# A change to a kernel

A Trainium2 kernel in raw Bass for eight cores. Each change is traced through the code before it is run; then its result is given, and at the end why.

## The inputs

From the reference program:

~~~python
kernel_name = 'mk_macaron_d1_jaxref_2048_83812c'
def setup_inputs(seed: int = 0):
    np.random.seed(seed)
    _w = jnp.asarray
    def _L0_attn_setup():
        import jax, jax.numpy as jnp
        import numpy as np
        import math
        HIDDEN = 2048
        NUM_HEADS = 16
        NUM_KV_HEADS = 4
        HEAD_DIM = 128
        GROUPS = NUM_HEADS // NUM_KV_HEADS
        BATCH = 1
        SEQ = 4096
        THETA = 10000.0
        def _rope(x):
            seq = x.shape[2]
            freqs = 1.0 / THETA ** (jnp.arange(0, HEAD_DIM, 2, dtype=jnp.float32) / HEAD_DIM)
            angles = jnp.arange(seq, dtype=jnp.float32)[:, None] * freqs[None, :]
            cos = jnp.cos(angles)[None, None]
            sin = jnp.sin(angles)[None, None]
            x1 = x[..., 0::2]
            x2 = x[..., 1::2]
            rot = jnp.stack([x1 * cos - x2 * sin, x1 * sin + x2 * cos], axis=-1)
            return rot.reshape(x.shape)
        key = jax.random.key(seed)
        kx, kq, kk, kv, ko = jax.random.split(key, 5)
        scale = 0.02
        x = jax.random.normal(kx, (BATCH, SEQ, HIDDEN), dtype=jnp.float32)
        Wq = jax.random.normal(kq, (NUM_HEADS * HEAD_DIM, HIDDEN), dtype=jnp.float32) * scale
        Wk = jax.random.normal(kk, (NUM_KV_HEADS * HEAD_DIM, HIDDEN), dtype=jnp.float32) * scale
        Wv = jax.random.normal(kv, (NUM_KV_HEADS * HEAD_DIM, HIDDEN), dtype=jnp.float32) * scale
        Wo = jax.random.normal(ko, (HIDDEN, NUM_HEADS * HEAD_DIM), dtype=jnp.float32) * scale
        return {'x': x, 'Wq': Wq, 'Wk': Wk, 'Wv': Wv, 'Wo': Wo}
    _L0_attn_in = _L0_attn_setup()
    def _L0_ffn_setup():
        import jax, jax.numpy as jnp
        import numpy as np
        EPS = 1e-08
        def _quantize(w):
            gamma = jnp.mean(jnp.abs(w))
            return jnp.clip(jnp.round(w / (gamma + EPS)), -1.0, 1.0)
        def _bitlinear(x, w):
            return jnp.matmul(x, _quantize(w).T)
        key = jax.random.key(seed)
        k1, k2, k3, k4 = jax.random.split(key, 4)
        d, h = (2048, 5632)
        x = jax.random.normal(k1, (4, 2048, d), dtype=jnp.float32)
        w1 = jax.random.normal(k2, (h, d), dtype=jnp.float32)
        w2 = jax.random.normal(k3, (h, d), dtype=jnp.float32)
        w3 = jax.random.normal(k4, (d, h), dtype=jnp.float32)
        return {'x': x, 'w1': w1, 'w2': w2, 'w3': w3}
    _L0_ffn_in = _L0_ffn_setup()
    _d = {
        "L0_attn_x": _L0_attn_in["x"],
        "L0_attn_Wq": _L0_attn_in["Wq"],
        "L0_attn_Wk": _L0_attn_in["Wk"],
        "L0_attn_Wv": _L0_attn_in["Wv"],
        "L0_attn_Wo": _L0_attn_in["Wo"],
        "L0_ffn_w1": _L0_ffn_in["w1"],
        "L0_ffn_w2": _L0_ffn_in["w2"],
        "L0_ffn_w3": _L0_ffn_in["w3"],
    }
    _x0 = _d["L0_attn_x"]
    _d["L0_attn_x"] = jax.random.normal(jax.random.fold_in(jax.random.key(seed), 1), (8, 2048, 2048), dtype=_x0.dtype)
    del _x0
    return _d
~~~

## The kernel

This version passes the check below. Parts that the changes do not touch are left out, as marked.

~~~python
import math
import numpy as np
import ml_dtypes
from collections import namedtuple
import concourse.bass as bass
import concourse.mybir as mybir
from concourse.bass_utils import run_bass_kernel_spmd
F32 = mybir.dt.float32
BF16 = mybir.dt.bfloat16
F8 = mybir.dt.float8e4
F16 = mybir.dt.float16
AF = mybir.ActivationFunctionType
# ... lines 13 to 15 left out
P = 128
NEG = 1.0e30
NCORES = 8
S, D, F, HD, NKV = 2048, 2048, 5632, 128, 4
THETA = 1e4
TT = 512
# ... lines 22 to 25 left out
FC = F // P
# ... lines 27 to 29 left out
TSUB = TT // P
NW = F * D
INVSQ = 1.0 / math.sqrt(HD)
FG = FC // 4
NSTEP = NTT * NH * TSUB
NSLOT = NSTEP + 4 + D // 512 * TSUB
LN2, LN3 = 16, 32
# ... lines 37 to 40 left out
NB = NTT // 2
# ... lines 42 to 44 left out
Job = namedtuple("Job", "kind m i slot load")
Up = namedtuple("Up", "bs bs3 wu wum wc wcm us u2 u3 ud sg pair0 s_wu s_wc s_tc s_fu s_fa s_fv")
def ws_jobs():
    pts = {}
    def add(key, kind, m, i, load=True):
        pts.setdefault(key, []).append((kind, m, i, load))
    for i in list(range(9, FC)) + list(range(9)):
        add(("G", 0, 0), "g", 0, i)
    for i in range(4):
        add(("G", 0, 1), "q", 0, i, False)
    g2, g3, q3 = list(range(6, FC)) + list(range(6)), list(range(FC)), list(range(FC))
    for g in range(FG):
        for tt in range(NB):
            for k in range(2):
                i = (g + 1) * 4 + 2 * tt + k
                if g < FG - 1:
                    add(("A", g, tt), "q", 0, i, i >= 9)
                elif tt == 1:
                    add(("A", g, tt), "q", 1, 2 * k, False)
                    add(("A", g, tt), "q", 1, 2 * k + 1, False)
            for _ in range(3 if g < 2 and tt == 0 else 2):
                if g2 and (g, tt) < (FG - 1, 1):
                    add(("A", g, tt), "g", 1, g2.pop(0))
    for g in range(FG):
        for tt in range(NB):
            for k in range(2):
                i = (g + 1) * 4 + 2 * tt + k
                if g < FG - 1:
                    add(("B", g, tt), "q", 1, i, i >= 6)
            if g < 10 and g % 5 < 4 and tt == 1 or g == FG - 1:
                add(("B", g, tt), "g", 2, g3.pop(0))
    for i in range(7):
        for _ in range(5):
            if g3:
                add(("U", i, 0), "g", 2, g3.pop(0))
    for i in range(9, 21):
        for _ in range(2 if i % 3 == 2 else 3):
            add(("U", i, 0), "q", 2, q3.pop(0))
    for p in range(3):
        for fg in range(0, 8, 2):
            add(("C", p, fg), "q", 2, q3.pop(0))
    cast = [(n, r) for n, c in (("wk", KC), ("wv", KC), ("wq", DC), ("wo", DC)) for r in range(c)]
    for p in range(4, 4 * NTT):
        for fg in range(0, FG, 3):
            if cast:
                n, r = cast.pop(0)
                add(("C", p, fg), "c", n, r)
    assert not (g2 or g3 or q3 or cast)
    out, nxt, held = {}, 0, {}
# ... lines 94 to 100 stand in the diff
                nxt += 1
                held[slot] = (m, i)
            else:
                slot = [s for s in held if held[s] == (m, i)][0]
            out.setdefault(key, []).append(Job(kind, m, i, slot, load))
    return out
def attention_slots():
    slots = {}
    def put(n, *item):
        slots.setdefault(n, []).append(item)
    def project(items, first, step):
        for i, it in enumerate(items):
            n = int(first + i * step)
            put(n, *it)
            if it[0] in "KQ":
                put(n + 1, "T", *it)
    def kvq(t):
        return ([("V", t, u) for u in range(TSUB)] + [("K", t, k) for k in range(KC)]
                + [("Q", t, h) for h in range(NH)])
    def norm(n, L):
# ... lines 121 to 142 stand in the diff
            for u in range(TSUB):
                norm(s0 + 4 + 5 * u, LN3 + u)
                norm(s0 + 40 + 6 * u, LN3 + TSUB + u)
            project(o, s0 + 5, 2.5)
    for u in range(TSUB):
        put(NSTEP + 5 + 2 * u, "B", u)
    put(NSTEP + 15, "S", 0)
    for db in range(NDB):
        for u in range(TSUB):
            put(NSTEP + 4 + db * TSUB + u, "O", NTT - 1, db, u)
    return slots
def build_program():
    nc = bass.Bass("TRN2", target_bir_lowering=False)
    def dram_in(name, shape, dt=F32):
        return nc.dram_tensor(name, shape, dt, kind="ExternalInput").ap()
# ... lines 158 to 168 left out
    y_out = nc.dram_tensor("y", [S, D], F32, kind="ExternalOutput").ap()
    X4 = x_in.rearrange("(b p) d -> p b d", p=P)
    Y4 = y_out.rearrange("(b p) d -> p b d", p=P)
    r1d = nc.dram_tensor("R1", [S, D], F32).ap()
    r2d = nc.dram_tensor("R2", [S, D], F32).ap()
    R14 = r1d.rearrange("(b p) d -> p b d", p=P)
    R24 = r2d.rearrange("(b p) d -> p b d", p=P)
    def dram_tmp(name, shape, dt):
        return nc.dram_tensor(name, shape, dt).ap()
    wqd = [dram_tmp("Qw%d" % (m + 1), [FC, P, D], F8) for m in range(3)]
# ... lines 179 to 186 left out
    def at(name, kb, cols, dt):
        return nc.alloc_sbuf_tensor_at(name, [P, cols], dt, offset=OFF0 + int(kb * KB))
    HT = at("HT", 0, DC * S // 2, BF16)
    XIN = [at("XIN%d" % i, kb, D, F32) for i, kb in enumerate((32, 40, 48, 56))]
    HB = [at("HB%d" % i, 64 + 4 * i, D, BF16) for i in range(2)]
    XN1 = at("XN1", 148, D, F32)
    HN1 = [at("HN1_%d" % i, 156 + 4 * i, D, BF16) for i in range(2)]
    BS1 = {k: at("BS1" + k, kb, 8 * TT, F16) for k, kb in
           {"11": 32, "21": 40, "T1": 48, "T2": 56, "T4": 64, "T3": 72, "22": 80}.items()}
    HIDST = [at("HIDST%d" % i, 182 + 4 * i, 4 * TT, BF16) for i in range(4)]
    XR = [at("XR%d" % i, 64 + 8 * i, 4 * 512, F32) for i in range(3)]
    WS = ([at("WS%d" % i, 88 + 8 * i, D, F32) for i in range(5)]
          + [at("WS%d" % (5 + i), 132 + 8 * i, D, F32) for i in range(4)])
# ... lines 200 to 205 stand in the diff
    GP = at("GP", 198, 3 * FC, F32)
    G3 = at("G3", 199, 4, F32)
# ... lines 208 to 213 stand in the diff
    AV = at("AV", 32, T128 * KVD, BF16)
    AQO = [at("AQO%d" % i, 48 + 16 * i, NH * TT, BF16) for i in range(2)]
    PT = at("PT", 80, T128 * TT, BF16)
    SSB = [at("SSB%d" % i, 96 + 8 * i, S, F32) for i in range(2)]
    PP = [at("PP%d" % i, 112 + 4 * i, S, BF16) for i in range(3)]
    ROPE = at("ROPE", 124, 2 * TT, F32)
    KST = [at("KST%d" % i, 128 + i, TT, BF16) for i in range(2)]
    SC1 = [at("SC1_%d" % i, 130 + 2 * i, TT, F32) for i in range(2)]
    SC2 = [at("SC2_%d" % i, 134 + 2 * i, TT, F32) for i in range(2)]
    RES = [at("RES%d" % i, 138 + 8 * i, 4 * 512, F32) for i in range(2)]
    WA = [at("WA%d" % i, kb, D, BF16) for i, kb in enumerate((156, 160, 182, 186, 164, 168, 172, 176))]
    BS = {k: at("BS" + k, kb, 8 * TT, F16) for k, kb in
          {"11": 0, "21": 8, "T1": 16, "T2": 24, "T4": 32, "T3": 48, "22": 56}.items()}
    HF = [at("HF%d" % i, 64 + 2 * i if i < 16 else 128 + 2 * (i - 16) if i < 28 else 172 + 2 * (i - 28), 2 * TT, F16)
          for i in range(FC)]
    W3R = [at("W3R%d" % i, kb, D, F8) for i, kb in enumerate((40, 42, 44, 46, 152, 204))]
    YR = [at("YR%d" % i, kb, 4 * 512, F32) for i, kb in enumerate((96, 162, 104))]
    XN2 = at("XN2", 154, D, F32)
# ... lines 232 to 240 left out
    thr = at("thr", c0 + 1.4375, 8, F32)
# ... lines 242 to 258 left out
    jobs = ws_jobs()
    def up_buffers(half, bs, wu, wc, temps, sg, pair0):
        def temp(name, k):
            return [at("%s%s_%d" % (half, name, w), temps + 4 * k + 2 * w, TT, F32) for w in range(2)]
        wu_ = [at("%sWU%d" % (half, i), kb, 4 * D, F8) for i, kb in enumerate(wu)]
        wc_ = [at("%sWC%d" % (half, i), kb, 4 * D, F8) for i, kb in enumerate(wc)]
        return Up(bs=bs, bs3={k: a.rearrange("p (k t) -> p k t", k=8) for k, a in bs.items()},
# ... lines 266 to 269 left out
                  s_wu=sems(half + "s_upload", 2), s_wc=sem(half + "s_upsums"), s_tc=sem(half + "s_xsums"),
                  s_fu=sem(half + "s_product"), s_fa=sem(half + "s_up_act"), s_fv=sem(half + "s_up_dve"))
    def jobs_at(ph, a, b):
        return jobs.get((ph, a, b), [])
    flat = [j for js in jobs.values() for j in js]
    nth, load_no, before = {}, {}, {}
    cnt, slot_loads, in_slot = {"g": 0, "q": 0, "c": 0}, [0] * 9, [None] * 9
    for j in flat:
        cnt[j.kind] += 1
        nth[j] = cnt[j.kind]
        before[j] = in_slot[j.slot]
        in_slot[j.slot] = j
        if j.load:
            slot_loads[j.slot] += 1
        load_no[j] = slot_loads[j.slot]
    NQ, NG, NCAST = cnt["q"], cnt["g"], cnt["c"]
    q_of = {(j.m, j.i): nth[j] for j in flat if j.kind == "q"}
    g_end = [max(nth[j] for j in flat if j.kind == "g" and j.m == m) for m in range(3)]
    def sem(name):
        return nc.alloc_semaphore(name)
    def sems(name, n):
        return [sem("%s%d" % (name, i)) for i in range(n)]
    s_const = sem("s_const")
    s_ws = sems("s_ws", 9)
# ... lines 294 to 299 stand in the diff
    s_thr = sem("s_thr")
    s_x = sems("s_xin", 4)
    s_x1 = sem("s_xlate")
    s_lnag = sem("s_lnag")
    s_lnsq = sem("s_lnsq")
    s_lnn = sem("s_lnn")
    s_lntr = sem("s_lntr")
    s_lnev = sem("s_lnev")
    s_up = sem("s_up")
# ... lines 309 to 315 stand in the diff
    s_hst = sems("s_hidstore", 4)
    s_hst1 = sems("s_hidstore1_", 4)
    s_hld = sems("s_hidload", FG)
    s_w3 = sems("s_w3load", 8)
    s_w3k = sems("s_w3keep", 6)
    s_xr = sems("s_xres", 3)
    s_dn = sem("s_down")
    s_cev = sem("s_downev")
    s_r1 = sems("s_r1store", 3)
    s_w3b = sems("s_w3load2_", len(W3R))
    s_fd = sem("s_down2")
    s_fy = sem("s_y")
# ... lines 328 to 333 stand in the diff
    s_kqev = sem("s_kqev")
    s_cos = sem("s_cos")
    s_sin = sem("s_sin")
    s_kr = sem("s_rotated")
    s_vev = sem("s_vev")
    s_qk = sem("s_qk")
    s_scev = sem("s_scev")
    s_exp = sem("s_exp")
    s_rc = sem("s_rc")
    s_nrm = sem("s_nrm")
    s_pt = sem("s_pt")
# ... lines 345 to 348 left out
    s_res = sems("s_res", 2)
    s_ores = sem("s_ores")
    s_r2 = sems("s_r2store", 2)
# ... lines 352 to 355 left out
    NIT = NB * FC
# ... lines 357 to 359 left out
    def items(n):
        return slots.get(n, [])
# ... lines 362 to 371 left out
    for n in range(NSTEP):
        chunk0.append(chunk0[-1] + step(n)[0] + 1)
        blk0.append(blk0[-1] + len(nblocks(n)))
        d = sum(by_dve(n, b) for b in range(len(nblocks(n))))
# ... lines 376 to 388 left out
    for u in range(TSUB):
        for b in range(2):
            x_no["L", LN2 + u, b] = len(x_read)
            x_read.append((s_lnev, 2 * (LN2 + u) + b + 1))
    for n in range(-1, NSLOT):
# ... lines 394 to 404 left out
        for it in items(n):
            if it[0] == "LT":
# ... lines 407 to 409 left out
            elif it[0] in "KVQTO":
# ... lines 411 to 415 left out
                elif it[0] == "T":
                    g_read.append((s_sin, kq_no[it[1:]] + 1))
                elif it[0] == "V":
# ... lines 419 to 430 left out
    for n in range(-1, NSLOT):
        for it in items(n):
# ... lines 433 to 436 left out
    for k, w in enumerate(wa_use):
# ... lines 438 to 441 left out
            n = max(n, item_slot[wa_last[wa_use[k - 8]]])
        assert n <= wa_first[w]
        wa_issue.append(n)
    LN2_AT = (6, 8, 10, 12)
    LN1_B = tuple(4 + 2 * k for k in range(T1))
    LN_STEP = 8
    n_late = 2 * TSUB
    LN1_AT = tuple(2 + 5 * t for t in range(T1))
    def late_work(lp):
        ev = [(4 + LN_STEP * k, "L", LN3 + n_late + k) for k in range(n_late)]
        ev += [(9 + LN_STEP * (TSUB + u), "B", u) for u in range(TSUB)]
# ... lines 453 to 460 stand in the diff
        u = L % TSUB
        if L < T1:
            return HT3[:, b * 8:(b + 1) * 8, L * 128:(L + 1) * 128]
        if L < LN2:
            part = (("11", "21"), ("T3", "22"))[(L - T1) // TSUB][b]
            return F1.bs3[part][:, :, u * 128:(u + 1) * 128]
        if L < LN3:
            return H2T3[:, b * 8:(b + 1) * 8, u * 128:(u + 1) * 128]
        part = (("11", "21"), ("T3", "22"))[(L - LN3) // TSUB % 2][b]
        return F2.bs3[part][:, :, u * 128:(u + 1) * 128]
    def stores_in_slot(n_all, n_slots, s):
# ... lines 472 to 477 stand in the diff
        return BANK[4 + g_no[key] % 2]
    def wait_g_free(e, key):
        k = g_no[key]
        if k < 2:
            e.wait_ge(s_cev, 4 * (NPASS - 1))
        else:
            e.wait_ge(g_read[k - 2][0], g_read[k - 2][1])
    def x_bank(key):
        return PSX[x_no[key] % 2]
    def wait_x_free(e, key):
        k = x_no[key]
        if k < 2:
            e.wait_ge(s_thr, 6)
# ... lines 491 to 493 left out
    W3_UP = 32
    def w3_stage(i):
        return WR[i % 8] if i < W3_UP else QS[i % 2]
    def w3_ring_step(r):
        return r // len(W3_RING) * FC + W3_RING[r % len(W3_RING)]
    def w3_ring_no(L):
        return L // FC * len(W3_RING) + W3_RING.index(L % FC)
    def pair_banks(q):
        return BANK[2 * (q % 3)], BANK[2 * (q % 3) + 1]
    def sync_ws(e, ph, a, b):
        for j in jobs_at(ph, a, b):
            if j.load:
                if before[j] is not None:
                    wait_job_done(e, before[j])
                e.dma_start(out=WS[j.slot][:, :], in_=src[j.m][j.i, :, :]).then_inc(s_ws[j.slot], 16)
    def sync_x(e, t):
        if t >= 4:
            e.wait_ge(s_lnn, t - 3)
        e.dma_start(out=XIN[t % 4][:, :], in_=x_in[t * P:(t + 1) * P, :]).then_inc(s_x[t % 4], 16)
    def sync_x1(e, t):
        if t == T1:
            wait_job_done(e, last_job(7, "GAB"))
        else:
            e.wait_ge(s_lnn, t)
# ... lines 518 to 524 left out
            e.wait_ge(s_hst[sl], 16 * (n // 4))
        e.dma_start(out=SIG[sl][:, :], in_=sigd[n, :, :]).then_inc(s_sld[sl], 16)
    def sync_hidload(e, tt, fg):
        n = fg * NTT + tt
        if tt > 0:
            e.wait_ge(s_dn, (4 * tt - 1) * FG + fg + 1)
        e.dma_start(out=HID[:, fg * 4 * TT:(fg + 1) * 4 * TT], in_=hidd[n, :, :]).then_inc(s_hld[fg], 16)
    def sync_xn(e, L):
        tt = L % 16 // TSUB
        for c in range(4 * tt, 4 * tt + 4):
            if L < LN3:
                e.wait_ge(s_r1[c % 3], 16 * (c // 3 + 1))
# ... lines 537 to 545 stand in the diff
            e.wait_ge(s_f, wa_last[wa_use[k - 8]] + 1)
        e.dma_start(out=WA[k % 8][:, :], in_=qd_t[w[0]][w[1], :, :]).then_inc(s_wa[k % 8], 16)
    def sync_rope(e, t):
        if t > 0:
            e.wait_ge(s_cos, t * (KC + NH))
            e.wait_ge(s_sin, t * (KC + NH))
# ... lines 552 to 558 stand in the diff
            e.wait_ge(s_dn, w3_ring_step(r - 8) + 1)
        if r < len(W3_RING):
            wait_w3_dumped(e, i)
        e.dma_start(out=WR[r % 8][:, :], in_=wqd[2][i, :, :]).then_inc(s_w3[r % 8], 16)
    def prog_sync(e):
        for d, s_ in consts:
            e.dma_start(out=d[:, :], in_=s_[:, :]).then_inc(s_const, 16)
        sync_x(e, 0)
        sync_x(e, 1)
        for k, j in enumerate(jobs_at("G", 0, 0)):
            if before[j] is not None:
                e.wait_ge(s_g, nth[before[j]])
            e.dma_start(out=WS[j.slot][:, :], in_=src[0][j.i, :, :]).then_inc(s_ws[j.slot], 16)
            if k in (0, 1):
                sync_x(e, k + 2)
            if k - 11 in LN1_AT and LN1_AT.index(k - 11) + 4 < T1:
                sync_x(e, LN1_AT.index(k - 11) + 4)
        for g in range(FG):
            for tt in range(NB):
                sync_ws(e, "A", g, tt)
        for n in range(2):
            sync_sigload(e, n)
        for n in range(2):
            sync_ws(e, "B", 0, n)
        for n in range(NB * FG):
            if n + 2 < NB * FG:
                sync_ws(e, "B", (n + 2) // NB, n % NB)
                sync_sigload(e, n + 2)
            if n + 2 in LN1_B:
                sync_x1(e, T1 + LN1_B.index(n + 2))
            if n == NB * FG - 4:
                sync_wu(e, F1, 0)
        for i in range(NI):
            if i > 0:
                sync_wu(e, F1, i)
            sync_ws(e, "U", i, 0)
        e.wait_ge(s_g, NG)
        for sl in range(7):
            wait_job_done(e, last_job(sl, "GABU"))
# ... lines 598 to 601 left out
        for i in range(W3_UP):
# ... lines 603 to 611 left out
        for p in range(NPASS):
            tt, db = divmod(p, NDB)
            for fg in range(FG):
# ... lines 615 to 618 left out
                if L < 6:
                    c = 8 + 4 * L
                    e.dma_start(out=W3K[L][:, :].rearrange("p (c d) -> p c d", c=4),
                                in_=wqd[2][c:c + 4, :, :].rearrange("c p d -> p c d")).then_inc(s_w3k[L], 16)
                if tt > 0 and db == 0:
                    sync_hidload(e, tt, fg)
                sync_ws(e, "C", p, fg)
                if fg == 2:
                    if p >= 3:
                        e.wait_ge(s_r1[p % 3], 16 * (p // 3))
                    e.dma_start(out=XR[p % 3][:, :].rearrange("p (b d) -> p b d", b=TSUB),
                                in_=X4[:, tt * TSUB:(tt + 1) * TSUB, db * 512:(db + 1) * 512]).then_inc(s_xr[p % 3], 16)
                if p in LN2_AT and fg == 0:
                    sync_xn(e, LN2 + LN2_AT.index(p))
            if p == NPASS - 2:
                for i in range(2):
                    e.wait_ge(s_cd[i], 16 * NCAST // 2)
                for k in range(4):
                    sync_wa(e, k)
# ... lines 638 to 645 stand in the diff
                if it[0] == "LA":
                    sync_xn(e, it[1])
            if n >= 0 and n % 64 == 4 and n // 64 < NTT - 1:
                sync_rope(e, n // 64 + 1)
            if n == NSTEP + 4:
                sync_wu(e, F2, 0)
                sync_wu(e, F2, 1)
        for j in range(NJ):
            for i in range(2, NI):
                sync_wu(e, F2, j * NI + i)
                if i == NI - 2:
                    for L in range(len(W3R)):
                        sync_w3b(e, j * ND + L)
            for l in range(ND):
# ... lines 660 to 663 left out
                if j == 0 and l >= LN_STEP and l % LN_STEP == 0 and l // LN_STEP <= n_late:
                    sync_xn(e, LN3 + n_late + l // LN_STEP - 1)
                if j == 0 and l in (70, 78):
                    sync_wu(e, F2, NI + (l - 70) // 8)
    def sync_wu(e, F, n):
# ... lines 669 to 671 left out
        elif F is F2:
            e.wait_ge(s_pt, blk0[NSTEP])
            e.wait_ge(s_kr, NTT * (KC + NH))
        elif n == 0:
            e.wait_ge(s_lnn, T128)
        else:
            e.wait_ge(s_up, 2 * NIT)
        if n == NI + 1:
            e.wait_ge(s_lntr, 2 * (LN3 + 2 * n_late))
        for m in range(2):
            if F is F1:
                for ft in (2 * i, 2 * i + 1):
                    G = ft // 4 + FG * m
                    e.wait_ge(s_wd[G % 2 * 4 + ft % 4], 16 * (G // 2 + 1))
            e.dma_start(out=F.wu[n % 2][:, m * 2 * D:(m + 1) * 2 * D].rearrange("p (c d) -> p c d", c=2),
                        in_=wqd[m][2 * i:2 * i + 2, :, :].rearrange("c p d -> p c d")).then_inc(F.s_wu[n % 2], 16)
    def sync_w3b(e, L):
        if L == 0:
            e.wait_ge(s_lntr, 2 * (LN3 + n_late))
# ... lines 691 to 694 left out
        e.dma_start(out=W3R[L % len(W3R)][:, :], in_=wqd[2][L % FC, :, :]).then_inc(s_w3b[L % len(W3R)], 16)
# ... lines 696 to 700 left out
            e.wait_ge(F2.s_fv, NV * NI * (j + 1))
        if p >= 3:
            e.wait_ge(s_ys[p % 3], 16 * (p // 3))
        tt, db = divmod(p, NDB)
        e.dma_start(out=YR[p % 3][:, :].rearrange("p (b d) -> p b d", b=TSUB),
                    in_=R24[:, tt * TSUB:(tt + 1) * TSUB, db * 512:(db + 1) * 512]).then_inc(s_yr[p % 3], 16)
    def pool_dumps(e, ph, a, b):
        for j in jobs_at(ph, a, b):
            if j.kind == "q":
                e.wait_ge(s_q, nth[j])
                if j.m < 2:
# ... lines 712 to 718 stand in the diff
                e.dma_start(out=qd_t[j.m][j.i, :, :], in_=CO[k % 2][:, :]).then_inc(s_cd[k % 2], 16)
    def pool_res(e, t, db):
        c = t * NDB + db
        if c >= 2:
            e.wait_ge(s_r2[c % 2], 16 * (c // 2))
        e.dma_start(out=RES[c % 2][:, :].rearrange("p (b d) -> p b d", b=TSUB),
                    in_=R14[:, t * TSUB:(t + 1) * TSUB, db * 512:(db + 1) * 512]).then_inc(s_res[c % 2], 16)
    def pool_r2(e, t, db):
        c = t * NDB + db
        e.wait_ge(s_ores, TSUB * (c + 1))
        e.dma_start(out=R24[:, t * TSUB:(t + 1) * TSUB, db * 512:(db + 1) * 512],
                    in_=RES[c % 2][:, :].rearrange("p (b d) -> p b d", b=TSUB)).then_inc(s_r2[c % 2], 16)
    def pool_norm(e, m):
        e.wait_ge(s_rc, m + 1)
        for b, (k0, rn) in enumerate(nblocks(m)):
# ... lines 734 to 743 left out
    def pool_add(e, it):
        i = kq_no[it]
        if it[0] == "K":
            dst = AK[:, it[2] * S + it[1] * TT:it[2] * S + (it[1] + 1) * TT]
        else:
            dst = AQO[it[1] % 2][:, it[2] * TT:(it[2] + 1) * TT]
        e.wait_ge(s_cos, i + 1)
        e.wait_ge(s_sin, i + 1)
        e.tensor_tensor(out=dst, in0=SC1[i % 2][:, :], in1=SC2[i % 2][:, :], op=ALU.add).then_inc(s_kr, 1)
    def prog_pool(e):
        pool_dumps(e, "G", 0, 1)
        for n in range(NB * FG):
            e.wait_ge(s_sig, 4 * (n + 1))
            e.dma_start(out=sigd[n, :, :], in_=SIG[n % 4][:, :]).then_inc(s_sst[n % 4], 16)
            pool_dumps(e, "A", n // NB, n % NB)
        for n in range(NB * FG):
# ... lines 760 to 764 left out
            pool_dumps(e, "B", g, tt)
        for n in range(NI):
            if n + 1 < NI:
                pool_sums(e, F1, n + 1)
            pool_dumps(e, "U", n, 0)
# ... lines 770 to 773 left out
        for p in range(NPASS):
            for fg in range(FG):
                pool_dumps(e, "C", p, fg)
# ... lines 777 to 779 left out
                        in_=XR[p % 3][:, :].rearrange("p (b d) -> p b d", b=TSUB)).then_inc(s_r1[p % 3], 16)
        for n in range(-1, NSLOT):
            if n == 0:
                for i in range(3):
                    e.wait_ge(s_r1[i], stores_in_slot(NPASS, 3, i))
            if 0 <= n - 1 < NSTEP:
                pool_norm(e, n - 1)
            for it in items(n):
                if it[0] in "KQ":
                    pool_cos(e, it)
                elif it[0] == "T":
# ... lines 791 to 796 stand in the diff
                    pool_r2(e, it[1], it[2])
            for it in items(n - 4):
                if it[0] == "O" and it[3] == TSUB - 1:
                    c = it[1] * NDB + it[2] + 2
                    if c < NPASS:
                        pool_res(e, c // NDB, c % NDB)
            for it in items(n):
                if it[0] == "S":
                    pool_sums(e, F2, it[1])
        pool_r2(e, NTT - 1, NDB - 1)
        for j in range(NJ):
# ... lines 808 to 819 left out
    def pool_sums(e, F, n):
# ... lines 821 to 824 left out
        elif F is F2:
            e.wait_ge(s_exp, NSTEP)
        elif n == 0:
# ... lines 828 to 833 left out
        e.tensor_tensor(out=c[:, 0, :, :], in0=a21, in1=a22, op=ALU.add, saturate=False).then_inc(s, 1)
        e.wait_ge(s, 4 * n + 1)
        e.tensor_tensor(out=c[:, 1, :, :], in0=c[:, 0, :, :], in1=a11, op=ALU.subtract,
                        saturate=False).then_inc(s, 1)
        e.tensor_tensor(out=c[:, 2, :, :], in0=a11, in1=a21, op=ALU.subtract, saturate=False).then_inc(s, 1)
        e.wait_ge(s, 4 * n + 2)
        e.tensor_tensor(out=c[:, 3, :, :], in0=a12, in1=c[:, 1, :, :], op=ALU.subtract,
                        saturate=False).then_inc(s, 1)
    def pe_ln2(e, L, stg):
        e.wait_ge(s_lnn, L + 1)
        for b in range(2):
            if L == T1:
                e.wait_ge(s_thr, 4)
# ... lines 847 to 852 left out
    def pe_thr(e, m):
        e.wait_ge(s_gred, m + 1)
        e.wait_ge(s_lnev, 2 * (T1 if m < 2 else T128))
        if m > 0:
            e.wait_ge(s_thr, 2 * m)
        e.matmul(PSW32[:, 0:1], ones[:, :], G3[:, m:m + 1], start=True, stop=True).then_inc(s_gmm, 1)
    def pe_up(e, G, tt):
        for fi in range(4):
            i = (G * NB + tt) * 4 + fi
            if i == NIT - 2:
                pe_thr(e, 1)
            m, ft = divmod(4 * G + fi, FC)
            if tt == 0:
                e.wait_ge(s_q, q_of[m, ft])
            if i - 6 >= NIT:
                e.wait_ge(s_hid, i - 6 - NIT + 1)
            elif i >= 6:
                e.wait_ge(s_sig, i - 5)
            w = WR[G % 2 * 4 + fi]
# ... lines 872 to 874 left out
            mm.then_inc(s_up, 1)
    def pe_lnt(e, L):
        e.wait_ge(s_lnn, L + 1)
# ... lines 878 to 883 left out
    def pe_lnt2(e, L):
        e.wait_ge(s_lnn, L + 1)
        for b in range(2):
            if L == LN3 + n_late:
# ... lines 888 to 901 left out
    def pe_kq(e, it):
        e.wait_ge(s_lnev, 2 * (LN2 + (it[1] + 1) * TSUB))
# ... lines 904 to 914 left out
    def pe_v(e, it):
        e.wait_ge(s_lnev, 2 * (LN2 + (it[1] + 1) * TSUB))
# ... lines 917 to 950 left out
    def pe_turn(e, m):
        for b, (k0, rn) in enumerate(nblocks(m)):
# ... lines 953 to 958 left out
    def pe_av(e, hh):
# ... lines 960 to 966 left out
        for kb in range(t * TSUB):
            e.matmul(bk, AV3[:, kb, g * 128:(g + 1) * 128], PT3[:, kb, 0:TT], start=(kb == 0), stop=False)
        for v in range(TSUB):
            kb = t * TSUB + v
            mm = e.matmul(bk[:, v * 128:TT], AV3[:, kb, g * 128:(g + 1) * 128], PT3[:, kb, v * 128:TT],
                          start=(kb == 0), stop=(v == TSUB - 1))
        mm.then_inc(s_av, 1)
    def prog_pe(e):
# ... lines 975 to 981 left out
        for n in range(NB * FG):
            pe_up(e, FG + n // NB, n % NB)
            if n - 1 in LN1_B:
                t = T1 + LN1_B.index(n - 1)
# ... lines 986 to 991 left out
        for p in range(NPASS):
            tt, db = divmod(p, NDB)
            bk = pair_banks(2 * p) + pair_banks(2 * p + 1)
            for fg in range(FG):
# ... lines 996 to 1021 left out
                if p in LN2_AT and fg == 8:
                    pe_lnt(e, LN2 + LN2_AT.index(p))
        e.wait_ge(s_lnev, 2 * (LN2 + TSUB))
        for n in range(-1, NSLOT):
# ... lines 1026 to 1031 left out
            for it in items(n):
                if it[0] == "LT":
                    pe_lnt(e, it[1])
                elif it[0] == "K" or it[0] == "Q":
                    pe_kq(e, it)
                elif it[0] == "T":
                    pe_perm(e, it)
                elif it[0] == "V":
                    pe_v(e, it)
                elif it[0] == "O":
                    pe_o(e, it)
        for j in range(NJ):
            e.wait_ge(s_lnev, 2 * (LN3 + n_late * (j + 1)))
            for n in range(j * NI, (j + 1) * NI):
                pe_step(e, F2, j, n)
            for lp in range(NJ * NDB):
                r0 = first_pair(j) + NI * len(PRODUCTS) + 2 * lp
                bk = pair_banks(r0) + pair_banks(r0 + 1)
                for fg in range(FG):
# ... lines 1051 to 1068 left out
                    if j == 0 and l >= LN_STEP - 1 and (l + 1) % LN_STEP == 0 and (l + 1) // LN_STEP <= n_late:
                        pe_lnt2(e, LN3 + n_late + (l + 1) // LN_STEP - 1)
# ... lines 1071 to 1074 left out
    def pair_read(F, r, w):
        if r < 0 and F is F1:
            return s_hid, NIT + 2 * r + w + 1
# ... lines 1078 to 1107 left out
    def act_sqrt(e, L):
        e.wait_ge(s_lnag, L + 1)
        e.activation(out=rstd[:, :], in_=mv[:, 1:2], func=AF.Sqrt, bias=eps[:, :]).then_inc(s_lnsq, 1)
# ... lines 1111 to 1129 left out
    def act_exp(e, m):
# ... lines 1131 to 1136 left out
        e.activation(out=PP[m % 3][:, 0:klen], in_=SSB[m % 2][:, 0:klen], func=AF.Exp, scale=-1.0,
                     bias=mxn2[:, m % 2:m % 2 + 1], accum_out=sums2[:, m % 2:m % 2 + 1]).then_inc(s_exp, 1)
# ... lines 1139 to 1142 left out
    def act_turn(e, m):
        _, _, u, _ = step(m)
        for b, (k0, rn) in enumerate(nblocks(m)):
# ... lines 1146 to 1151 left out
    def act_thr(e, m):
        e.wait_ge(s_gmm, m + 1)
        e.activation(out=thr[:, m:m + 1], in_=PSW32[:, 0:1], func=AF.Copy, scale=0.5 / NW,
                     bias=0.5e-8).then_inc(s_thr, 1)
        e.activation(out=thr[:, 4 + m:5 + m], in_=PSW32[:, 0:1], func=AF.Copy, scale=-0.5 / NW,
                     bias=-0.5e-8).then_inc(s_thr, 1)
    def act_jobs(e, ph, a, b):
        for j in jobs_at(ph, a, b):
            if j.kind == "g":
                act_gamma(e, j)
            elif j.kind == "c":
                k = nth[j] - 1
                e.wait_ge(s_ws[j.slot], 16 * load_no[j])
# ... lines 1165 to 1170 stand in the diff
            e.wait_ge(s_g, nth[j] - 1)
        e.activation(out=JUNK[:, :], in_=WS[j.slot][:, :], func=AF.Abs,
                     accum_out=GP[:, j.m * FC + j.i:j.m * FC + j.i + 1]).then_inc(s_g, 1)
    def prog_act(e):
        e.wait_ge(s_const, NCONST)
        for k, j in enumerate(jobs_at("G", 0, 0)):
            act_gamma(e, j)
            if k in LN1_AT:
                t = LN1_AT.index(k)
                if t > 0:
                    act_ln2(e, t - 1)
# ... lines 1182 to 1184 left out
        for n in range(NB * FG):
            for fi in range(4):
                i = 4 * n + fi
                if i == NIT - 2:
# ... lines 1189 to 1191 left out
                e.wait_ge(s_up, i + 1)
                e.activation(out=SIG[n % 4][:, fi * TT:(fi + 1) * TT], in_=BANK[i % 6],
                             func=AF.Sigmoid).then_inc(s_sig, 1)
            act_jobs(e, "A", n // NB, n % NB)
        for n in range(NB * FG):
            if n in LN1_B:
                act_sqrt(e, T1 + LN1_B.index(n))
                act_ln2(e, T1 + LN1_B.index(n))
            act_jobs(e, "B", n // NB, n % NB)
# ... lines 1201 to 1204 left out
        for p in range(NPASS):
            for fg in range(FG):
                act_jobs(e, "C", p, fg)
                if p in LN2_AT and fg == 4:
                    act_sqrt(e, LN2 + LN2_AT.index(p))
                if p in LN2_AT and fg == 8:
                    act_lnt(e, LN2 + LN2_AT.index(p))
        for n in range(-1, NSLOT):
# ... lines 1213 to 1221 left out
            for it in items(n):
                if it[0] == "LA":
                    act_sqrt(e, it[1])
                elif it[0] == "LT":
                    act_lnt(e, it[1])
                elif it[0] == "K" or it[0] == "Q":
                    act_kq(e, it)
                elif it[0] == "V":
                    act_v(e, it)
        for j in range(NJ):
            for n in range(j * NI, (j + 1) * NI):
                act_up(e, F2, j, n)
            if j == 0:
                for L in range(LN3 + n_late, LN3 + 2 * n_late):
                    act_sqrt(e, L)
                    act_ln2(e, L)
    def act_up(e, F, j, n):
        a = up_pair(F, n, 0)
# ... lines 1240 to 1247 stand in the diff
            e.wait_ge(s_lnn, LN3 + 2 * n_late)
        for w in range(2):
            if n > 0 and w == 1:
                e.wait_ge(F.s_fv, NV * (n - 1) + 7)
            e.wait_ge(F.s_fu, NP * n + w + 1)
            e.activation(out=F.us[w][:, :], in_=a[w], func=AF.Copy).then_inc(F.s_fa, 1)
        one_job()
        for k, (x1, done) in enumerate(((F.us, 3), (F.ud, 8), (F.u3, 12), (F.u2, 15))):
            e.wait_ge(F.s_fv, NV * n + done)
            e.activation(out=F.sg[k % 2][:, :], in_=x1[0][:, :], func=AF.Sigmoid).then_inc(F.s_fa, 1)
            one_job()
# ... lines 1259 to 1265 left out
        dve_self(i)
        e.wait_ge(s_dve, dv[0])
        if L > 0:
            e.wait_ge(s_lnsq, L)
        e.bn_aggr(out=mv[:, :], in_=stats[:, 0:24]).then_inc(s_lnag, 1)
    def dve_ln_apply(e, L, x, stg):
        e.wait_ge(s_lnsq, L + 1)
        dve_self(e.reciprocal(out=rstd[:, :], in_=rstd[:, :]))
        e.wait_ge(s_dve, dv[0])
        if L > 1:
            e.wait_ge(s_lntr, 2 * (L - 1))
# ... lines 1277 to 1283 stand in the diff
        dve_ln_stats(e, L, xn_of(L)[:, :])
    def dve_lb(e, L):
        dve_ln_apply(e, L, xn_of(L)[:, :], hn_of(L))
    def dve_xsums(e, F, j, u):
        b = {k: F.bs3[k][:, :, u * 128:(u + 1) * 128] for k in F.bs3}
        if F is F1:
            e.wait_ge(s_lnev, 2 * (T1 + TSUB + u + 1))
        else:
            if j == 0:
                e.wait_ge(s_av, NSTEP // 4)
            e.wait_ge(s_lnev, 2 * (LN3 + n_late * j + TSUB + u + 1))
# ... lines 1295 to 1300 left out
    def dve_up(e, F, j, n):
# ... lines 1302 to 1304 left out
        todo = [k for k in jobs_at("U", n, 0) if k.kind == "q"] if F is F1 else []
        def add(acc, q, w, out, done=0):
            if done:
                e.wait_ge(F.s_fv, v0 + done)
# ... lines 1309 to 1311 left out
        def hidden(sig, x2, half, block, done):
# ... lines 1313 to 1317 left out
            e.wait_ge(F.s_fv, v0 + done)
# ... lines 1319 to 1331 left out
        dve_quantise_these(e, todo[0:1])
# ... lines 1333 to 1335 left out
        dve_quantise_these(e, todo[1:2])
# ... lines 1337 to 1339 left out
        dve_quantise_these(e, todo[2:3])
# ... lines 1341 to 1348 left out
    def dve_ln_x1(e, t):
        if t == T1:
            wait_job_done(e, last_job(8, "GAB"))
        e.wait_ge(s_x1, 16 * (t - T1 + 1))
        dve_ln_stats(e, t, XN1[:, :])
        dve_ln_apply(e, t, XN1[:, :], HN1[t % 2])
    def dve_thr(e, m):
        e.wait_ge(s_g, g_end[m])
        e.tensor_reduce(out=G3[:, m:m + 1], in_=GP[:, m * FC:(m + 1) * FC], axis=AX.X,
                        op=ALU.add).then_inc(s_gred, 1)
    def dve_quantise(e, ph, a, b):
# ... lines 1360 to 1365 stand in the diff
            if j.m < 2:
                G = j.i // 4 + FG * j.m
                sl = G % 2 * 4 + j.i % 4
                dst = WR[sl]
                if G >= 2:
                    e.wait_ge(s_up, ((G - 2) * NB + NB - 1) * 4 + j.i % 4 + 1)
                    e.wait_ge(s_wd[sl], 16 * (G // 2))
            else:
                dst = w3_stage(j.i)
                if j.i >= W3_UP + 2:
                    wait_w3_dumped(e, j.i - 2)
                elif j.i < 8:
                    e.wait_ge(s_up, 2 * NIT)
                    e.wait_ge(s_wd[j.i], 16 * 11)
                elif j.i < W3_UP:
                    wait_w3_dumped(e, j.i - 8)
            if nth[j] > 1:
                e.wait_ge(s_q, nth[j] - 1)
            dve_self(e.tensor_scalar(out=QT[:, :], in0=WS[j.slot][:, :], scalar1=thr[:, 4 + j.m:5 + j.m],
                                     scalar2=None, op0=ALU.is_lt, saturate=False))
            e.wait_ge(s_dve, dv[0])
# ... lines 1387 to 1392 stand in the diff
            w = min(512, klen - c * 512)
            k = chunk0[n] + c
            e.wait_ge(s_qk, k + 1)
            if c > 0:
                e.wait_ge(s_scev, k)
            elif n >= 2:
                e.wait_ge(s_exp, n - 1)
            e.tensor_scalar(out=SSB[n % 2][:, c * 512:c * 512 + w], in0=BANK[k % 4][:, 0:w], scalar1=1.0,
                            scalar2=(None if c == 0 else mxn2[:, n % 2:n % 2 + 1]), op0=ALU.mult, op1=ALU.min,
                            accum_out=mxn2[:, n % 2:n % 2 + 1]).then_inc(s_scev, 1)
    def dve_recip(e, m):
# ... lines 1404 to 1407 left out
    def dve_turn(e, m):
        _, _, u, _ = step(m)
        for b, (k0, rn) in enumerate(nblocks(m)):
# ... lines 1411 to 1432 left out
    def prog_dve(e):
# ... lines 1434 to 1436 left out
        dve_quantise(e, "G", 0, 1)
        for n in range(NB * FG):
            if n == NB * FG - 1:
                dve_thr(e, 1)
            dve_quantise(e, "A", n // NB, n % NB)
        for n in range(NB * FG):
            sl = (n + 2) % 4
            for fi in range(4):
                i = NIT + 4 * n + fi
                if fi == 0:
                    e.wait_ge(s_sld[sl], 16 * (n // 4 + 1))
                e.wait_ge(s_up, i + 1)
                h = SIG[sl][:, fi * TT:(fi + 1) * TT]
                e.tensor_tensor(out=h, in0=h, in1=BANK[i % 6], op=ALU.mult).then_inc(s_hid, 1)
            dve_quantise(e, "B", n // NB, n % NB)
            if n in LN1_B:
                dve_ln_x1(e, T1 + LN1_B.index(n))
# ... lines 1454 to 1463 left out
        for p in range(NPASS):
            tt, db = divmod(p, NDB)
            if p in LN2_AT:
                dve_la(e, LN2 + LN2_AT.index(p))
                dve_lb(e, LN2 + LN2_AT.index(p))
# ... lines 1469 to 1475 left out
            for fg in range(FG):
                dve_quantise(e, "C", p, fg)
        for n in range(-1, NSLOT):
# ... lines 1479 to 1487 left out
            for it in items(n):
                if it[0] == "LA":
                    dve_la(e, it[1])
                elif it[0] == "LB":
                    dve_lb(e, it[1])
                elif it[0] == "T":
                    dve_sin(e, it)
                elif it[0] == "O":
                    dve_o(e, it)
                elif it[0] == "B":
                    dve_xsums(e, F2, 0, it[1])
        for j in range(NJ):
# ... lines 1500 to 1504 left out
            for lp in range(NJ * NDB):
                if j == 0:
                    for kind, v in late_work(lp):
                        if kind == "L":
# ... lines 1509 to 1567 left out
    base.update(wq=col_tiles(Wq), wk=col_tiles(Wk), wv=down_tiles(Wv), wo=down_tiles(Wo),
                w1=col_tiles(w1), w2=col_tiles(w2), w3=down_tiles(w3))
# ... lines 1570 to 1586 left out
~~~

## The check

Each version is built for the chip and then run in the instruction-level simulator with its race detector on. The run must end, and the outputs must be finite and agree with the reference within bounds. A version can fail by a data race, a semaphore race, a deadlock, NaN or inf, wrong values, a read of memory that it has not written, or a refusal by the build. The simulator fills memory that was never written with NaN and refuses most reads of bytes that still belong to an earlier tile. The race detector takes semaphore waits and drains, with what follows from them, as order. Queue order serves between TensorE's matmuls and transposes, except in the row-tile case below; on another engine it does not order a compute instruction's write after an earlier compute instruction's read, whatever the distance. It also counts as data races, when nothing orders them, two engines on one PSUM bank and 32-partition quadrant, reads included; two matmuls from different row tiles of one tiling mode into one bank and quadrant; and two Pool instructions in which different Q7 cores both read or both write the same 16 partitions, the cores being counted from each operand's start partition. A wait on an engine's compute instruction covers its earlier compute instructions. Most reads of SBUF or PSUM bytes last written under another tensor's name are refused, padding included.

## Change 1, to the kernel above

~~~diff
--- before.py
+++ after.py
@@ -94,7 +94,7 @@
     for key, js in pts.items():
         for kind, m, i, load in js:
             if load:
-                lo, hi = {"G": (0, 9), "A": (0, 9), "B": (0, 7), "U": (0, 7), "C": (5, 8 if kind == "c" else 9)}[key[0]]
+                lo, hi = {"G": (0, 9), "A": (0, 9), "B": (0, 7), "U": (0, 6), "C": (5, 8 if kind == "c" else 9)}[key[0]]
                 if not lo <= nxt < hi:
                     nxt = lo
                 slot = nxt
@@ -121,22 +121,30 @@
         put(n, "LA", L)
         put(n + 1, "LB", L)
         put(n + 3, "LT", L)
+    B1 = LN2 + TSUB
+    beside = {4: (("LA", B1), ("LB", B1)), 9: (("LA", B1 + 1), ("LB", B1 + 1)), 18: (("LA", B1 + 2),)}
     last = None
-    for it in kvq(0):
+    for k, it in enumerate(kvq(0)):
         put(-1, *it)
         if last is not None and last[0] in "KQ":
             put(-1, "T", *last)
         last = it
+        for extra in beside.get(k, ()):
+            put(-1, *extra)
     put(-1, "T", *last)
+    for extra in (("LT", B1), ("LB", B1 + 2), ("LA", B1 + 3), ("LT", B1 + 1), ("LB", B1 + 3)):
+        put(-1, *extra)
+    put(0, "LT", B1 + 2)
+    put(1, "LT", B1 + 3)
     for t in range(NTT):
         s0 = t * NH * TSUB
         o = [("O", t - 1, db, u) for db in range(NDB) for u in range(TSUB)] if t else []
         if t < NTT - 1:
-            for u in range(TSUB):
-                norm(s0 + (3 * u if t == 0 else 2 + 6 * u), LN2 + (t + 1) * TSUB + u)
+            for u in range(TSUB if t else 0):
+                norm(s0 + 2 + 6 * u, LN2 + (t + 1) * TSUB + u)
             project(o, s0 + 5, 1.25)
             if t == 0:
-                project(kvq(1), s0 + 14, 2)
+                project(kvq(1), s0 + 3, 2.45)
             else:
                 project(kvq(t + 1), s0 + 25, 1.5)
         else:
@@ -200,6 +208,7 @@
     JUNK = at("JUNK", 128, D, BF16)
     HID = at("HID", 88, FC * TT, BF16)
     W3K = [at("W3K%d" % i, 16 + 8 * i, 4 * D, F8) for i in range(6)]
+    SGN = [at("SGN%d" % i, kb, D, F8) for i, kb in enumerate((146, 144, 142, 140))]
     WR = [at("WR%d" % i, 164 + 2 * i, D, F8) for i in range(8)]
     QT = at("QT", 180, D, F8)
     SIG = [at("SIG%d" % i, 182 + 4 * i, 4 * TT, BF16) for i in range(4)]
@@ -208,6 +217,7 @@
     QS = [at("QS%d" % i, 200 + 2 * i, D, F8) for i in range(2)]
     CO = [at("CO%d" % i, 182 + 4 * i, D, BF16) for i in range(2)]
     XN = at("XN", 190, D, F32)
+    XNB = at("XNB", 146, D, F32)
     HN = [at("HN%d" % i, 198 + 4 * i, D, BF16) for i in range(2)]
     H2T = at("H2T", 0, DC * TT, BF16)
     AK = at("AK", 16, KC * S, BF16)
@@ -294,6 +304,7 @@
     s_g = sem("s_gamma_tile")
     s_q = sem("s_quantised")
     s_c = sem("s_cast")
+    s_sign = sem("s_sign")
     s_dve = sem("s_dve_self")
     s_gred = sem("s_gred")
     s_gmm = sem("s_gmm")
@@ -309,7 +320,7 @@
     s_sig = sem("s_sig")
     s_hid = sem("s_hid")
     s_wd = sems("s_wdump", 8)
-    s_qd = sems("s_w3dump", 8)
+    s_qd = sems("s_w3dump", 2)
     s_cd = sems("s_castdump", 2)
     s_sst = sems("s_sigstore", 4)
     s_sld = sems("s_sigload", 4)
@@ -328,6 +339,7 @@
     s_yr = sems("s_yres", 3)
     s_ys = sems("s_ystore", 3)
     s_xn = sem("s_xn")
+    s_xnb = sem("s_xnb")
     s_wa = sems("s_wa", 8)
     s_rope = sem("s_rope")
     s_f = sem("s_item")
@@ -453,8 +465,13 @@
         return [(kind, v) for at_, kind, v in sorted(ev) if at_ // FG == lp]
     def sum_at(b):
         return [u for u in range(TSUB) if LN1_B[TSUB + u] + 2 == b]
+    LN_B = (LN2 + TSUB + 1, LN2 + TSUB + 3)
     def xn_of(L):
-        return XN if L < LN3 + n_late else XN2
+        return XNB if L in LN_B else XN if L < LN3 + n_late else XN2
+    def xn_loaded(L):
+        if L in LN_B:
+            return s_xnb, 16 * (LN_B.index(L) + 1)
+        return s_xn, 16 * (L - LN2 + 1 - sum(b < L for b in LN_B))
     def hn_of(L):
         return HN[L % 2] if L < LN3 + n_late else HN2[L % 2]
     def ln_dst(L, b):
@@ -472,6 +489,7 @@
         return 16 * len(range(s, n_all, n_slots))
     def wait_job_done(e, j):
         e.wait_ge({"g": s_g, "q": s_q, "c": s_c}[j.kind], nth[j])
+    SIGNED = [j for key, js in jobs.items() if key[0] == "U" for j in js if j.kind == "q"]
     def last_job(slot, phases):
         return [j for key, js in jobs.items() if key[0] in phases for j in js if j.slot == slot][-1]
     def g_bank(key):
@@ -537,9 +555,9 @@
             else:
                 e.wait_ge(s_r2[c % 2], 16 * (c // 2 + 1))
         if L > LN2:
-            e.wait_ge(s_lnn, L)
+            e.wait_ge(s_lnn, L - 1 if LN_B[0] <= L <= LN_B[1] else L)
         row = L % 16 * P
-        e.dma_start(out=xn_of(L)[:, :], in_=(r1d if L < LN3 else r2d)[row:row + P, :]).then_inc(s_xn, 16)
+        e.dma_start(out=xn_of(L)[:, :], in_=(r1d if L < LN3 else r2d)[row:row + P, :]).then_inc(xn_loaded(L)[0], 16)
     def sync_wa(e, k):
         w = wa_use[k]
         if k >= 8:
@@ -552,7 +570,10 @@
         e.dma_start(out=ROPE[:, 0:TT], in_=cropec[:, t * TT:(t + 1) * TT]).then_inc(s_rope, 16)
         e.dma_start(out=ROPE[:, TT:2 * TT], in_=cropes[:, t * TT:(t + 1) * TT]).then_inc(s_rope, 16)
     def wait_w3_dumped(e, i):
-        e.wait_ge(s_qd[i % 8], 16 * (i // 8 + 1))
+        if i < W3_UP:
+            e.wait_ge(s_wd[i % 8], 16 * (11 + i // 8 + 1))
+        else:
+            e.wait_ge(s_qd[i % 2], 16 * ((i - W3_UP) // 2 + 1))
     def sync_w3(e, r):
         i = W3_RING[r % len(W3_RING)]
         if r >= 8:
@@ -638,8 +659,12 @@
         e.wait_ge(s_dn, NPASS * FG)
         sync_rope(e, 0)
         k = 4
+        sync_xn(e, LN2 + TSUB)
+        sync_xn(e, LN2 + TSUB + 1)
         for n in range(-1, NSLOT):
             while k < len(wa_use) and wa_issue[k] <= n:
+                if k in (16, 20):
+                    sync_xn(e, LN2 + TSUB + 2 + (k - 16) // 4)
                 sync_wa(e, k)
                 k += 1
             for it in (items(0) + items(1) if n < 0 else items(n + 2)):
@@ -712,7 +737,8 @@
                     sl = (j.i // 4 + FG * j.m) % 2 * 4 + j.i % 4
                     e.dma_start(out=wqd[j.m][j.i, :, :], in_=WR[sl][:, :]).then_inc(s_wd[sl], 16)
                 else:
-                    e.dma_start(out=wqd[2][j.i, :, :], in_=w3_stage(j.i)[:, :]).then_inc(s_qd[j.i % 8], 16)
+                    done = s_wd[j.i % 8] if j.i < W3_UP else s_qd[j.i % 2]
+                    e.dma_start(out=wqd[2][j.i, :, :], in_=w3_stage(j.i)[:, :]).then_inc(done, 16)
             elif j.kind == "c":
                 k = nth[j] - 1
                 e.wait_ge(s_c, k + 1)
@@ -791,6 +817,8 @@
                     pool_add(e, it[1:])
             if n == 0:
                 pool_res(e, 0, 0)
+            if n == 40:
+                e.wait_ge(s_lnn, LN2 + 2 * TSUB)
                 pool_res(e, 0, 1)
             for it in items(n - 2):
                 if it[0] == "O" and it[3] == TSUB - 1:
@@ -1165,6 +1193,16 @@
                 if k >= 2:
                     e.wait_ge(s_cd[k % 2], 16 * (k // 2))
                 e.activation(out=CO[k % 2][:, :], in_=WS[j.slot][:, :], func=AF.Copy).then_inc(s_c, 1)
+    def act_sign(e, j):
+        k = SIGNED.index(j)
+        e.wait_ge(s_ws[j.slot], 16 * load_no[j])
+        if k >= 4:
+            e.wait_ge(s_q, nth[SIGNED[k - 4]])
+        elif k == 0:
+            wait_job_done(e, last_job(6, "GAB"))
+        e.wait_ge(s_thr, 6)
+        e.activation(out=SGN[k % 4][:, :], in_=WS[j.slot][:, :], func=AF.Sign,
+                     bias=thr[:, j.m:j.m + 1], saturate=False).then_inc(s_sign, 1)
     def act_gamma(e, j):
         e.wait_ge(s_ws[j.slot], 16 * load_no[j])
         if nth[j] > 1:
@@ -1240,8 +1278,9 @@
         todo = list(jobs_at("U", n, 0)) if F is F1 else []
         assert len(todo) <= 5
         def one_job():
-            if todo and todo[0].kind == "g":
-                act_gamma(e, todo.pop(0))
+            if todo:
+                (act_gamma if todo[0].kind == "g" else act_sign)(e, todo[0])
+                todo.pop(0)
         if n > 0:
             e.wait_ge(F.s_fa, NA * (n - 1) + 3)
         if n == NI:
@@ -1277,7 +1316,7 @@
         e.tensor_scalar(out=stg[:, 0:D], in0=x, scalar1=mv[:, 0:1], scalar2=rstd[:, :],
                         op0=ALU.subtract, op1=ALU.mult).then_inc(s_lnn, 1)
     def dve_la(e, L):
-        e.wait_ge(s_xn, 16 * (L - LN2 + 1))
+        e.wait_ge(*xn_loaded(L))
         if L == LN2:
             for i in range(FC - 8, FC):
                 wait_w3_dumped(e, i)
@@ -1360,6 +1399,9 @@
         dve_quantise_these(e, [j for j in jobs_at(ph, a, b) if j.kind == "q"])
     def dve_quantise_these(e, todo):
         for j in todo:
+            if j in SIGNED:
+                dve_quantise_signed(e, j)
+                continue
             if j.load:
                 e.wait_ge(s_ws[j.slot], 16 * load_no[j])
             e.wait_ge(s_thr, 2 * (j.m + 1))
@@ -1387,6 +1429,17 @@
             e.scalar_tensor_tensor(out=dst[:, :], in0=WS[j.slot][:, :], scalar=thr[:, j.m:j.m + 1],
                                    in1=QT[:, :], op0=ALU.is_gt, op1=ALU.subtract,
                                    saturate=False).then_inc(s_q, 1)
+    def dve_quantise_signed(e, j):
+        k = SIGNED.index(j)
+        dst = w3_stage(j.i)
+        if j.i < 8:
+            e.wait_ge(s_up, 2 * NIT)
+            e.wait_ge(s_wd[j.i], 16 * 11)
+        else:
+            wait_w3_dumped(e, j.i - 8)
+        e.wait_ge(s_sign, k + 1)
+        e.scalar_tensor_tensor(out=dst[:, :], in0=WS[j.slot][:, :], scalar=thr[:, j.m:j.m + 1],
+                               in1=SGN[k % 4][:, :], op0=ALU.is_gt, op1=ALU.min, saturate=False).then_inc(s_q, 1)
     def dve_scores(e, n):
         t, h, u, klen = step(n)
         for c in range(t + 1):
~~~

### Trace

1. The hunks in order.
- `ws_jobs`: "U" loads use slots 0..5 instead of 0..6.
- `attention_slots`: layer norms of LN2+4..LN2+7 (L=20..23) move into slots -1, 0 and 1. `kvq(1)` starts at slot 3 with step 2.45.
- New buffers: SGN0..3 at KiB 146, 144, 142, 140 (2 KiB each) and XNB at 146..154.
- Semaphores: `s_sign` and `s_xnb` are new, and `s_qd` shrinks from 8 to 2.
- `xn_of`, `xn_loaded`, `sync_xn`, `dve_la`: L=21 and 23 go to XNB.
- `wait_w3_dumped` and `pool_dumps`: tiles 0..31 count on `s_wd`, tiles 32..43 on `s_qd[i%2]`.
- Sync: explicit `sync_xn` for 20..23.
- Pool: `pool_res(e, 0, 1)` moves to n=40, behind `s_lnn`.
- ACT: `act_sign`, called from `one_job`. DVE: `dve_quantise_signed`.

2. Arithmetic of the new quantiser. ScalarE gives sign(w+thr), VectorE min(w>thr, sign). For w>thr this is min(1,1)=1, inside the band min(0,1)=0, below -thr min(0,-1)=-1, and at -thr it is 0. The affine is one fused multiply-add with a single rounding, as the Trainium skill's ScalarE page says, so the sign is exact. The values -1, 0 and 1 are exact in float8e4. All operands are SBUF tiles on all partitions, legal for both engines.

3. Which jobs are SIGNED? In "U", i=9..20 gives 2 jobs where i%3==2 (11, 14, 17, 20) and 3 elsewhere: 8+24=32, tiles 0..31, matching `W3_UP = 32`. The gammas of m=2: 10 in "B", 34 left for 7×5=35 places, so all end by i=6. Trips 9 and later hold only q jobs, at most 3 against five `one_job` calls.

4. SGN memory. WS6 starts at 132+8=140 and ends at 148, exactly the four SGN tiles. "U" no longer loads slot 6; the first sign has `wait_job_done(e, last_job(6, "GAB"))`, and later signs follow it on ACT. Can a "C" load overwrite SGN while it is being read, given that `before[j]` for slot 6 is a "B" job? The sync program waits `last_job(sl, "GABU")` for slots 0..6 before "C". With 32 jobs cycling over slots 0..5, that includes the last U q job on `s_q`, which covers earlier DVE reads. Closed.

5. SGN reuse. Sign k≥4 waits `s_q` of SIGNED[k-4]; k=4 reuses tile 0 after job 0, and k=31 reuses tile 3 after job 27. The DVE reader waits `s_sign` k+1. That wait carries the `s_ws` and `s_thr` waits with it, since ACT passed them first. The next load of a WS slot waits `s_q` of its q job, which follows the sign. QT is not touched by signed jobs, so losing the nth-1 wait exposes nothing; the first "C" job waits nth-1 itself.

6. Can ACT and DVE wait on each other in "U"? Sign k needs job k-4, which lies at least one trip back. Sign 0 of a trip follows the `us` copies, sign 1 the wait for `done` 3, sign 2 the wait for 8. DVE must have issued 3 and 8 steps before its second and third quantise. Those lines (1319 to 1339) are left out; thirteen lines precede the first quantise. Where ACT runs `act_thr(e, 2)` is also left out, but the old DVE job of trip 9 already needed `s_thr` 6, on an engine that feeds ACT trip 9. The printed lines show no cycle. With six slots, loads of trip 10 wait for trips 8 or earlier, and those of trip 12 for trip 10 or earlier; no load waits on its own trip.

7. Dump counts. Each `s_wd[sl]` receives 22/2=11 dumps from w1 and w2. Tile 0 waits 16*11 and `s_up` 2*NIT; tile 8 waits `wait_w3_dumped(0)` = 16*12; tile 31 waits tile 23, 16*(11+2+1)=16*14. The last wait, tile 31's own, is 16*15, and 11+4=15 dumps exist. Each dump follows a quantise that waited for the previous dump on that semaphore, so no two are in flight on one. Tiles 32..43 give `s_qd` six dumps each: tile 34 waits tile 32 at 16, and tile 43 asks (43-32)//2+1=6. `dve_la` at LN2 asks tiles 36..43, at most 6. These agree.

8. XN and XNB counts. XN loads run 16,17,18,19,20,22,24: L=20 asks 16*5, L=22 asks 16*(7-1)=96, the sixth; L=24 asks 16*(9-2)=112, the seventh. XNB asks 16, then 32. Overwrites: L=22 waits `s_lnn` 21 (20 applied, XN free); 23 waits 22 (21 applied, XNB free); 21 waits 20; 24 waits 24. The two buffers keep separate semaphores, as the Trainium skill's DMA page asks for loads in flight together.

9. XNB bytes 146..154 overlap WS6, WS7, SGN and RES1 (138+8=146). The WS casts ended: sync waited both `s_cd` totals at p=NPASS-2, so ACT's reads precede. RES1 is written by `pool_res(0,1)`, now at n=40 after `s_lnn` LN2+8=24, meaning 23 was applied. Its first reader is O of tile 0 in slot 69, behind `s_res`. Closed.

10. Slot -1 by hand. The order is V0..3, K0, LA20, LB20, K1, T(K0), ..., Q1, T(Q0), LA21, LB21, ..., Q10, T(Q9), LA22, ..., T(Q15), LT20, LB22, LA23, LT21, LB23. On DVE, LB20 waits ACT's sqrt 20, which sits after K0 on ACT; no later PE item is required. LB22 waits `s_lntr` 2*21, i.e. PE's LT20, which comes earlier in the list; ACT's LT20 precedes its sqrt 23, and LA23 follows LB22 on DVE. LB23 waits LT21, listed before it. HN alternates by L%2 under that wait.

11. Does sync block? `sync_xn(22)` sits before WA load 16, for Q8; it needs LB20, placed after item 4. `sync_xn(23)` before load 20, for Q12, needs LB21, after Q1. Loads 8..15 need only earlier items. Both loads are issued at n=-1, as their predecessors are used in slot -1. No cycle appears.

12. H2T is single. LT20 writes it while tile 0's projections read it? PE issues LT20's transposes after Q15; ACT waits for them, and MATMULs complete in program order. LT23 is in slot 1, before V of tile 1 in slot 3, which also waits `s_lnev` 2*(LN2+8). `kvq(1)` ends at int(3+23*2.45)=59, with T at 60, before LT24 in slot 69 and step 64. `sync_rope(1)` at n=4 precedes K0 of tile 1 at slot 12. WA 32 waits V3 at slot 10, before Q0 at 22, so the assertion holds. x and g bank numbers are built from the same item lists.

13. Forecast: a pass is likely. The riskiest new access is SGN over WS6, closed by `last_job(6, "GAB")` before it and the slot loop over "GABU" after it. The remaining doubts are the unseen DVE positions of step 6 and the acceptance of `saturate=False` on an fp8 Sign activation; no printed line contradicts either.

Verdict before the run: it passes the check (chance of passing: 80 in 100).

### Result

The version passed the check. It also gave the right result on a Trainium2 chip.

## Why change 1 passed

A near version failed with a data race:

~~~text
RaceCondition: Single-core race (core 0)
READ(thr_209) without proper synchronization with prior op WRITE(thr_209) which is Activation instruction #327, but this READ is only synchronized with Activation instructions through #324.
Prior Instruction I-29565 : ACT Activation out=[dt.float32@thr_209_set+2:[[8, 128], [1, 1]]] in=[dt.float32@PSW_set:[[512, 128], [1, 1]], 0.000000005, 0.000000043348832563920456, 0] func=ActivationFunctionType.Copy  update:S[s_thr]++1
[cut]
~~~

From that version to this one:

~~~diff
--- before.py
+++ after.py
@@ -1201,4 +1201,5 @@
         elif k == 0:
             wait_job_done(e, last_job(6, "GAB"))
+        e.wait_ge(s_thr, 6)
         e.activation(out=SGN[k % 4][:, :], in_=WS[j.slot][:, :], func=AF.Sign,
                      bias=thr[:, j.m:j.m + 1], saturate=False).then_inc(s_sign, 1)
~~~

The change adds a ScalarE reader of `thr`: `act_sign` passes `bias=thr[:, j.m:j.m + 1]` with `j.m` equal to 2. That column is written on the same engine by `act_thr`, as `e.activation(out=thr[:, m:m + 1], ...).then_inc(s_thr, 1)`. The writer and the reader share one queue, and a same-engine read after write on ScalarE still needs a semaphore wait or an explicit drain; the message applies that rule, and the Trainium skill's VectorE page reports a ScalarE accumulator output read stale as the next operation's scale operand.

The line that keeps it right is `e.wait_ge(s_thr, 6)` in `act_sign`. Each `act_thr` adds 2, so three calls give 6, and the wait covers the write of column 2.

The near version lacks only that line. Its message names a read of `thr` ordered only through Activation instruction #324 against the write by #327, instruction I-29565, whose output is `thr` at offset 2 with `update:S[s_thr]++1`: column 2. The reader is not named, but it is an `act_sign`: the added wait stands there, and VectorE's signed reads wait for `s_sign`, which covers ScalarE's earlier write. In the earlier kernel all U quantising was on VectorE, where `dve_quantise_these` has `e.wait_ge(s_thr, 2 * (j.m + 1))`, which is 6 for `j.m` 2. The signed path skips that line by its `continue`, so the wait had to move to ScalarE.

The trace in hindsight. The forecast was right. Step 5 touches the deciding line: "That wait carries the `s_ws` and `s_thr` waits with it". That explains VectorE's reads, but no step asks whether ScalarE's own read of `thr` needs the wait after `act_thr` on the same queue, and step 13 names SGN over WS6 as the riskiest access instead. One slot number in step 9 is false: slot 69 holds the O of tile 0 with db 0, which uses RES0. RES1 belongs to db 1, whose first O is in slot int(69 + 4 * 1.25) = 74; slot 40 precedes both, so the conclusion of step 9 stands. The other counts recheck: 32 signed jobs, 11 plus 4 dumps per `s_wd`, six per `s_qd`, 112 for L=24. Step 6 rested on left-out VectorE lines and on the unseen place of `act_thr(e, 2)`; the result settles both for the simulator, and settles that the build takes the Sign activation on fp8 with `saturate=False`.

To carry over. When work moves to another engine, list every small operand it reads there and find a semaphore wait on that engine for each; where the same engine's queue wrote the operand earlier, a wait or an explicit drain is still needed.
